# Transformer layer: windowed attention, test-time-trained fast weights, routed expert feed-forward

A Trainium2 kernel in raw Bass, and a series of changes to it. Each change is traced through the code, then its result is given.

The kernel handles four sequences of 256 tokens as eight tiles of 128 tokens, in the order given by `ORDER`. One list, `SCHEDULE`, interleaves the steps of attention, of the fast-weight update and of the expert feed-forward; every compute engine walks the same list and runs its own branch of each step. Semaphores that count one increment per step order the engines against each other, and `link` makes an engine wait for its own instruction through a chain semaphore. Small buffers have two slots chosen by `n % 2`, and the PSUM tensors `GU0`, `GU1`, `DN`, `SC`, `PT`, `OT`, `X` and `Y` are reused by many steps. The sync engine loads the weights and the packed parameters `par`, whose part `lrb` is the bias of the learning rate.

## The inputs

The reference program's inputs, by name, type and shape:

~~~text
L0_attn_hidden_states: float32 [4, 256, 256]
L0_attn_Wqkv: float32 [768, 256]
L0_attn_Wo: float32 [256, 256]
L0_attn_q_norm_w: float32 [256]
L0_attn_k_norm_w: float32 [256]
L0_attn_w0: float32 [4, 64, 64]
L0_attn_w1: float32 [4, 64, 64]
L0_attn_w2: float32 [4, 64, 64]
L0_attn_lr_w: float32 [12, 256]
L0_attn_lr_b: float32 [12]
L0_attn_qk_scale: float32 [256, 2]
L0_attn_qk_offset: float32 [256, 2]
L0_attn_ttt_norm_w: float32 [64]
L0_ffn_topk_idx: int32 [2, 128, 4]
L0_ffn_topk_weight: float32 [2, 128, 4]
L0_ffn_gate_weight: float32 [16, 176, 256]
L0_ffn_up_weight: float32 [16, 176, 256]
L0_ffn_down_weight: float32 [16, 256, 176]
~~~

## The kernel

This version passes the check below. Parts that the changes do not touch are left out, as marked.

~~~python
import math
from contextlib import ExitStack
import concourse.bass as bass
from concourse import mybir
F32 = mybir.dt.float32
BF16 = mybir.dt.bfloat16
I32 = mybir.dt.int32
ALU = mybir.AluOpType
ACT = mybir.ActivationFunctionType
AX = mybir.AxisListType
P = 128
B, S, D = 4, 256, 256
H, HD = 16, 16
NH, FD = 4, 64
E, I, TOPK = 16, 176, 4
DK = D // P
FT = E * I // P
NPAIR = NH // 2
VPAD = 16
NPAR = 6 * D + FD + 3 * NH
MASKED = -1.0e30
BASE_LR_INV = 0.001 + math.log(-math.expm1(-0.001))
ORDER = [(1, 0), (1, 1), (2, 0), (0, 0), (2, 1), (0, 1), (3, 0), (3, 1)]
NT = len(ORDER)
def unit_heads(t, u):
    return [2 * u, 2 * u + 1, 8 + 2 * u, 9 + 2 * u] if t == 0 else [2 * u, 2 * u + 1]
KV_SLOT = {1: 0, 2: 1, 0: 0, 3: 1}
UNITS = [4 if t == 0 else 8 for _, t in ORDER]
UBASE = [sum(UNITS[:n]) for n in range(NT + 1)]
def schedule():
    ffn = [[("G", f), ("G1", f)] + sum(
        ([("F", f, i)] + ([("D", f, i - 1)] if i else []) for i in range(FT)), [])
        + [("D", f, FT - 1), ("FE", f)] for f in range(2)]
    steps = [("L", 0), ("G", 0), ("P1", 0), ("G1", 0), ("P2", 0), ("C",), ("N", 0), ("N2", 0)]
    ffn1, ffn2 = ffn[0][2:], ffn[1]
    steps += ffn1[:8]
    ffn1 = ffn1[8:]
    steps += [("P3", 0), ("P4", 0)]
    for n in range(NT + 1):
        last, here, nxt = n - 1 >= 0, n < NT, n + 1 < NT
        misc = ([("L", n + 1)] if nxt else []) + ([("O0", n - 1), ("O1", n - 1)] if last else []) + ([("P1", n + 1)] if nxt else []) \
            + ([("Ta", n)] if here else []) + ([("O2", n - 1)] if last else []) \
            + ([("P2", n + 1)] if nxt else []) + ([("O3", n - 1)] if last else []) \
            + ([("Tb", n)] if here else []) + ([("N", n + 1)] if nxt else []) \
            + ([("Tc1", n)] if here else []) + ([("N2", n + 1), ("P3", n + 1)] if nxt else []) \
            + ([("Tc2", n)] if here else []) + ([("P4", n + 1)] if nxt else []) \
            + ([("Tc3", n)] if here else [])
        fill = []
        if n < 2:
            k = len(ffn1) // 3 if n == 0 else len(ffn1)
            fill, ffn1 = ffn1[:k], ffn1[k:]
        if n == 6:
            at = misc.index(("O3", n - 1)) + 1
            fill = [None] * 22 + ffn2[:14]
            ffn2 = ffn2[14:]
        if n == 7:
            fill, ffn2 = ffn2[:24], ffn2[24:]
        if n == 8:
            fill, ffn2 = ffn2, []
        units = UNITS[n] if here else 1
        slots = []
        for u in range(units):
            slots.append([])
        out = []
        for u in range(units):
# ... lines 66 to 68 left out
            while a or f:
# ... lines 70 to 73 left out
                if len(f) > len(a):
                    mix.append(f.pop(0))
            if here:
                half = len(mix) // 2
                out += [("S", n, u)] + mix[:half] + [("T", n, u)] + mix[half:] + [("V", n, u)]
# ... lines 79 to 82 left out
SCHEDULE = schedule()
def build(nc, x_d, wff_d, wqkv_d, wo_d, w02_d, w1_d, idx_d, topw_d, par_d, ident_d, mask_d, small_d, expand_d,
          out_d):
    ctx = ExitStack()
    with ctx:
        def sb(name, shape, dt=F32):
            return ctx.enter_context(nc.sbuf_tensor(name, shape, dt))
        def bank(name, dt=F32, n=512):
            return ctx.enter_context(nc.psum_tensor(name, [P, n], dt))
        def sem(name):
            return ctx.enter_context(nc.semaphore(name))
# ... lines 94 to 108 left out
        INIT = 2
# ... lines 110 to 192 left out
        GU = [bank("GU0"), bank("GU1")]
        DN = bank("DN")
        SC = bank("SC")
        PT = bank("PT")
        OT = bank("OT")
        X = bank("X")
        Y = bank("Y")
# ... lines 200 to 231 left out
        def heads(ap, n, w):
            return ap.rearrange("p (n w) -> p n w", n=n, w=w)
        def spread(ap, n, w):
            return ap.unsqueeze(2).broadcast_to([P, n, w])
        def w_old(n):
            b, t = ORDER[n]
            return INIT if t == 0 else KV_SLOT[b]
        block = ctx.enter_context(nc.Block())
        @block.sync
        def _(sp):
# ... lines 242 to 244 left out
            sp.dma_start(wqkv[:], wqkv_d).then_inc(l_wqkv, 16)
            sp.dma_start(par[:], par_d.partition_broadcast(P)).then_inc(l_par, 16)
            sp.dma_start(small[:], small_d).then_inc(l_small, 16)
            sp.dma_start(idx_i[:], idx_d).then_inc(l_route, 16)
# ... lines 249 to 253 left out
            for h in range(NH):
# ... lines 255 to 258 left out
                sp.dma_start(w1ho[rows, INIT, p, FD * a:FD * a + FD], w1_d[h, 1]).then_inc(l_init, 16)
            for i in range(1, FT // 2):
                sp.dma_start(wff[:, 2 * i:2 * i + 2, :], wff_d[:, 2 * i:2 * i + 2, :]).then_inc(l_wff[i], 16)
                if i == 2:
# ... lines 263 to 273 left out
        def _(pool):
            links = [0]
            def link(ins):
                links[0] += 1
                ins.then_inc(pool_chain, 1)
                pool.wait_ge(pool_chain, links[0])
            pool.memset(w02[:], 0.0).then_inc(zeroed, 1)
            pool.memset(w1oh[:], 0.0).then_inc(zeroed, 1)
            pool.memset(w1ho[:], 0.0).then_inc(zeroed, 1)
            pool.memset(vS[:, :, :, D:D + VPAD], 0.0).then_inc(consts, 1)
            link(pool.memset(halfc[:, 0:8], -0.5))
            link(pool.memset(halfc[:, 8:16], 0.5))
            pool.wait_ge(l_par, 16)
            pool.wait_ge(l_small, 16)
            link(pool.tensor_scalar(qknw[:, 0:D], qknw[:, 0:D], HD ** -0.5, None, ALU.mult))
            link(pool.tensor_scalar(scl, scl, 0.5, None, ALU.mult))
            link(pool.tensor_scalar(lrb, lrb, BASE_LR_INV, None, ALU.add))
            nw = qknw.rearrange("p (h k d) -> p h k d", k=2, d=8)
            for t in range(2):
                co = cosw[:, t].rearrange("p (h k d) -> p h k d", k=2, d=8)
                si_ = sinw[:, t].rearrange("p (h k d) -> p h k d", k=2, d=8)
                for k in range(2):
                    def angle(a):
                        return trig[:, t, a].unsqueeze(1).broadcast_to([P, 2 * H, 8])
                    pool.tensor_tensor(co[:, :, k], nw[:, :, k], angle(0), ALU.mult)
                    last = pool.tensor_tensor(si_[:, :, k], nw[:, :, 1 - k], angle(1 + k), ALU.mult)
            last.then_inc(trig_ready, 1)
            for step in SCHEDULE:
                kind, n = step[0], step[1] if len(step) > 1 else 0
                if kind == "L":
                    s = n % 2
                    pool.wait_ge(ln_stats, n + 1)
                    link(pool.tensor_scalar(lve[:, s:s + 1], lmv[:, s, 1:2], 1e-5, None, ALU.add))
                    pool.tensor_tensor(lrs[:, s:s + 1], lve[:, s:s + 1], halfc[:, 0:1], ALU.pow).then_inc(ln_rstd, 1)
                elif kind == "G":
                    pool.wait_ge(fstats, n + 1)
                    link(pool.tensor_scalar(fve[:], fmv[:, :, 1], 1e-5, None, ALU.add))
                    pool.tensor_tensor(frs[:], fve[:], halfc[:, 0:2], ALU.pow).then_inc(frstd, 1)
                elif kind == "F":
                    i = step[2]
                    m = n * FT + i
                    pool.wait_ge(gated, m + 1)
                    if m >= 3:
                        pool.wait_ge(down_done, m - 2)
                    if m == 0:
                        pool.wait_ge(coefx_ready, FT // 2)
                    pool.tensor_tensor(fh[:, m % 3], fb[:, m % 2], coefx[:, i], ALU.mult).then_inc(h_ready, 1)
                elif kind == "P2":
                    s, t = n % 2, ORDER[n][1]
                    pool.wait_ge(ss_ready, n + 1)
                    link(pool.tensor_scalar(msqk[:, s], ssqk[:, s], 1.0 / D, 1e-6, ALU.mult, ALU.add))
                    pool.tensor_tensor(rqk[:, s], msqk[:, s], halfc[:, 0:2], ALU.pow).then_inc(rqk_ready, 1)
                    pool.wait_ge(silu_ready, n + 1)
# ... lines 327 to 329 left out
                    link(pool.tensor_tensor(f1[:], s2[:], scl, ALU.mult))
                    pool.tensor_tensor(f2[:], f1[:], off, ALU.add).then_inc(f_ready, 1)
                    pool.wait_ge(qk_scaled, n + 1)
                    pool.wait_ge(f_ready, n + 1)
                    if n == 0:
                        pool.wait_ge(trig_ready, 1)
                    pool.tensor_tensor(rp1[:], qks[:], cosw[:, t], ALU.mult)
                    src = qks[:].rearrange("p (h k d) -> p h k d", k=2, d=8)
# ... lines 338 to 340 left out
                    link(pool.tensor_tensor(dst[:, :, 1], src[:, :, 0], tab[:, :, 1], ALU.mult))
                    pool.tensor_tensor(rope[:], rp1[:], rp2, ALU.add).then_inc(rope_ready, 1)
                elif kind == "N":
                    s = n % 2
# ... lines 345 to 355 left out
                    link(pool.tensor_tensor(lr[:, s], lz[:, 18], z[:, 2], ALU.add))
                    pool.tensor_scalar(lrh[:, s], lr[:, s, NH:2 * NH], 0.5, None, ALU.mult).then_inc(lr_ready, 1)
                elif kind == "Ta":
                    s = n % 2
                    pool.wait_ge(grads_ready, n + 1)
                    pool.wait_ge(lr_ready, n + 1)
                    if n >= 1:
# ... lines 363 to 375 left out
                elif kind == "Tc3":
                    pool.wait_ge(tt_ready, n + 1)
                    pool.tensor_tensor(heads(ttw[:], NH, FD), heads(tt[:], NH, FD),
                                       ttw_w.unsqueeze(1).broadcast_to([P, NH, FD]), ALU.mult).then_inc(ttw_ready, 1)
                elif kind == "O1":
                    pool.wait_ge(attn_ready, n + 1)
                    pool.wait_ge(ttw_ready, n + 1)
                    pool.tensor_tensor(yS[:], aS[:], ttw[:], ALU.add).then_inc(y_ready, 1)
        @block.scalar
        def _(act):
            links = [0]
            def link(ins):
                links[0] += 1
                ins.then_inc(act_chain, 1)
                act.wait_ge(act_chain, links[0])
            for step in SCHEDULE:
                kind, n = step[0], step[1] if len(step) > 1 else 0
                if kind == "C":
                    for i in range(0, FT // 2, 2):
                        act.wait_ge(coefx_psum, i + 1)
                        act.activation(coefx[:, 2 * i:2 * i + 2], heads(GU[i % 2][:], 2, D), ACT.Copy)\
                           .then_inc(coefx_ready, 1)
                        if i + 1 < FT // 2:
                            act.wait_ge(coefx_psum, i + 2)
                            act.activation(coefx[:, 2 * i + 2:2 * i + 4], heads(GU[1][:], 2, D), ACT.Copy)\
                               .then_inc(coefx_ready, 1)
                elif kind == "G1":
                    act.wait_ge(fxT_psum, n + 1)
# ... lines 404 to 477 left out
                elif kind == "O2":
                    act.wait_ge(yT_psum, n + 1)
                    act.activation(yT[:], heads(Y[:, 0:D], DK, P), ACT.Copy).then_inc(yT_ready, 1)
        @block.vector
        def _(dve):
            links = [0]
            def link(ins):
                links[0] += 1
                ins.then_inc(dve_chain, 1)
                dve.wait_ge(dve_chain, links[0])
# ... lines 488 to 491 left out
            for step in SCHEDULE:
# ... lines 493 to 531 left out
                elif kind == "F":
                    m = n * FT + step[2]
                    s, G = m % 2, GU[m % 2]
                    dve.wait_ge(fth_ready, m + 1)
                    if m >= 1:
                        dve.wait_ge(gated, m)
                    if m >= 2:
                        dve.wait_ge(h_ready, m - 1)
                    link(dve.scalar_tensor_tensor(fa[:], fth[:, s], 1.0, G[:, 0:D], ALU.add, ALU.mult))
                    dve.tensor_tensor(fb[:, s], fa[:], G[:, D:2 * D], ALU.mult).then_inc(gated, 1)
                elif kind == "FE":
                    dve.wait_ge(down_done, (n + 1) * FT)
                    x0 = xs[:, 0].rearrange("p t d -> p (t d)")
                    dve.tensor_tensor(x0, x0, DN[:], ALU.add).then_inc(ffn_added, 1)
                elif kind == "P1":
                    (b, t), s = ORDER[n], n % 2
                    dve.wait_ge(ln_rstd, n + 1)
                    if n >= 1:
                        dve.wait_ge(xnT_psum, n)
                    dve.tensor_scalar(xn[:], xs[:, b, t], lmv[:, s, 0:1], lrs[:, s:s + 1],
                                      ALU.subtract, ALU.mult).then_inc(xn_ready, 1)
                elif kind == "P2":
                    (b, t), s = ORDER[n], n % 2
                    dve.wait_ge(trig_ready, 1)
                    dve.wait_ge(th_ready, n + 1)
                    if n >= 1:
                        dve.wait_ge(f_ready, n)
                    dve.scalar_tensor_tensor(s2[:], th[:, 0:512], 1.0, qks[:], ALU.add, ALU.mult)
                    dve.scalar_tensor_tensor(s2v[:, s], th[:, 512:768], 1.0, vS[:, KV_SLOT[b], t, 0:D],
                                             ALU.add, ALU.mult)
                    link(dve.tensor_tensor(z[:, 0], z[:, 4], lrb, ALU.add))
                    dve.tensor_scalar(z[:, 2], z[:, 0], 0.0, None, ALU.max)
                    link(dve.tensor_scalar(z[:, 3], z[:, 0], -1.0, None, ALU.mult))
                    dve.tensor_tensor(z[:, 1], z[:, 0], z[:, 3], ALU.max).then_inc(silu_ready, 1)
                    dve.wait_ge(rqk_ready, n + 1)
                    dve.wait_ge(silu_ready, n + 1)
                    dve.tensor_scalar(qks[:, 0:D], qks[:, 0:D], rqk[:, s, 0:1], None, ALU.mult)
                    dve.tensor_scalar(qks[:, D:2 * D], qks[:, D:2 * D], rqk[:, s, 1:2], None, ALU.mult)\
                       .then_inc(qk_scaled, 1)
                elif kind == "N":
                    dve.wait_ge(sqf_ready, n + 1)
                    dve.tensor_reduce(ss8[:], heads(sqf[:], 2 * NH, FD), AX.X, ALU.add).then_inc(ss8_ready, 1)
                    dve.wait_ge(ez_ready, n + 1)
                    link(dve.tensor_scalar(z[:, 3], ez[:], 2.0, None, ALU.add))
                    dve.reciprocal(rz[:], z[:, 3]).then_inc(rz_ready, 1)
                elif kind == "N2":
                    s = n % 2
                    dve.wait_ge(nrm_ready, n + 1)
                    link(dve.tensor_scalar(inv8[:, 0], nrm[:], 1e-12, None, ALU.add))
                    link(dve.reciprocal(inv8[:, 1], inv8[:, 0]))
                    if n >= 1:
# ... lines 583 to 585 left out
                elif kind == "P3":
# ... lines 587 to 589 left out
                    for k in range(2):
                        last = dve.tensor_scalar(qTm[:, s, k], heads(Y[:, 0:D], 2, P), head_mask[:, k:k + 1], None,
                                                 ALU.mult)
                    last.then_inc(qkT_ready, 1)
                elif kind == "S":
                    nh = 4 if ORDER[n][1] == 0 else 2
                    q = UBASE[n] + step[2]
                    dve.wait_ge(scores_ready, q + 1)
                    dve.tensor_reduce(nmax[:, q % 2, 0:nh], heads(SC[:], nh, 512 // nh), AX.X, ALU.max, negate=True)\
                       .then_inc(nmax_ready, 1)
                elif kind == "T":
                    q = UBASE[n] + step[2]
                    if q % 2 == 0:
                        dve.wait_ge(pT_psum, q + 1)
                        if q >= 2:
                            dve.wait_ge(pv_done, q - 1)
                        dve.tensor_copy(pT[:, q % 2], PT[:]).then_inc(pT_ready, 1)
                elif kind == "O0":
                    dve.wait_ge(pv_done, UBASE[n + 1])
                    if n >= 1:
                        dve.wait_ge(attn_ready, n)
                    dve.reciprocal(rinv[:], rsum[:, n % 2])
                    dve.tensor_copy(oS[:], OT[:]).then_inc(oS_ready, 1)
                elif kind == "O1":
                    dve.wait_ge(o_psum, n + 1)
                    dve.wait_ge(oS_ready, n + 1)
                    if n >= 1:
                        dve.wait_ge(y_ready, n)
                    o = X[:].rearrange("p (h w) -> p h w", w=2 * HD)[:, :, 0:HD]
                    dve.tensor_tensor(heads(aS[:], H, HD), o, spread(rinv[:], H, HD), ALU.mult)\
                       .then_inc(attn_ready, 1)
                elif kind == "O3":
                    b, t = ORDER[n]
                    dve.wait_ge(wo_psum, n + 1)
                    dve.tensor_tensor(xs[:, b, t], xs[:, b, t], X[:, 0:D], ALU.add).then_inc(x2_ready, 1)
                elif kind == "Ta":
                    g = X[:].rearrange("p (h k d) -> p h k d", h=NPAIR, k=2)
                    gate, up, dh = g[:, :, 0], g[:, :, 1], heads(Y[:, 0:D], NPAIR, P)
                    dve.wait_ge(ta_ready, n + 1)
                    if n >= 1:
                        dve.wait_ge(dd_ready, n)
                        dve.wait_ge(tb_psum, n)
                    link(dve.tensor_scalar(sg[:], ta[:], 0.5, 0.5, ALU.mult, ALU.add))
                    link(dve.tensor_tensor(heads(si[:], NPAIR, P), heads(sg[:], NPAIR, P), gate, ALU.mult))
                    dve.tensor_tensor(heads(hid[:], NPAIR, P), heads(si[:], NPAIR, P), up, ALU.mult)
                    dve.tensor_tensor(heads(dhp[:], NPAIR, P), heads(si[:], NPAIR, P), dh, ALU.mult)
                    link(dve.tensor_tensor(heads(q1[:], NPAIR, P), gate, heads(si[:], NPAIR, P), ALU.subtract))
                    link(dve.scalar_tensor_tensor(q3[:], q1[:], 1.0, sg[:], ALU.add, ALU.mult))
                    link(dve.tensor_tensor(heads(tg[:], NPAIR, P), heads(q3[:], NPAIR, P), dh, ALU.mult))
                    dve.tensor_tensor(heads(dg[:], NPAIR, P), heads(tg[:], NPAIR, P), up, ALU.mult).then_inc(grads_ready, 1)
                elif kind == "Tb":
                    old, new, t = w_old(n), KV_SLOT[ORDER[n][0]], ORDER[n][1]
# ... lines 642 to 644 left out
                    for a in range(2):
                        rows = slice(FD * a, FD * a + FD)
                        c1 = slice(FD * a, FD * (a + 1))
                        dve.tensor_tensor(w02[rows, new, :, :, c1], w02[rows, old, :, :, c1],
                                          X[rows, :].rearrange("p (n k c) -> p n k c", n=NPAIR, k=2)[:, :, :, c1],
                                          ALU.add)
                        if t == 0:
                            dve.tensor_tensor(w1oh[rows, new, :, c1], w1oh[rows, old, :, c1],
                                              heads(Y[rows, D:2 * D], NPAIR, 2 * FD)[:, :, c1], ALU.add)
                        last = dve.tensor_tensor(w1ho[rows, new, :, c1], w1ho[rows, old, :, c1],
                                                 heads(Y[rows, 0:D], NPAIR, 2 * FD)[:, :, c1], ALU.add)
# ... lines 656 to 665 left out
                elif kind == "Tc2":
                    dve.wait_ge(sqo_ready, n + 1)
                    dve.tensor_reduce(ss4[:], heads(sqo[:], NH, FD), AX.X, ALU.add).then_inc(ss4_ready, 1)
                elif kind == "Tc3":
                    dve.wait_ge(r4_ready, n + 1)
                    if n >= 1:
                        dve.wait_ge(yT_psum, n)
                    dve.tensor_tensor(heads(tt[:], NH, FD), heads(Y[:, 0:D], NH, FD), spread(r4[:], NH, FD), ALU.mult)\
                       .then_inc(tt_ready, 1)
        @block.tensor
        def _(pe):
            def wait_all(*pairs):
                for s, v in pairs:
                    pe.wait_ge(s, v)
            pe.wait_ge(l_ident, 16)
            for step in SCHEDULE:
                kind, n = step[0], step[1] if len(step) > 1 else 0
                if kind == "C":
# ... lines 684 to 690 left out
                    for i in range(FT):
                        j = i // 2
                        if i % 2 == 0 and j >= 2:
                            pe.wait_ge(coefx_ready, j - 1)
                        mm = pe.matmul(GU[j % 2][:, (i % 2) * D:(i % 2 + 1) * D], expand[:, i * P:(i + 1) * P],
                                       coefT[:], start=True, stop=True)
                        if i % 2:
                            mm.then_inc(coefx_psum, 1)
                elif kind == "G1":
                    pe.wait_ge(fxn_ready, n + 1)
                    if n:
                        pe.wait_ge(gated, n * FT)
                    for t in range(2):
                        for k in range(DK):
# ... lines 705 to 707 left out
                elif kind == "F":
                    i = step[2]
                    m = n * FT + i
                    if i == 0:
                        pe.wait_ge(fxT_ready, n + 1)
                        if n == 0:
                            pe.wait_ge(coefx_ready, FT // 2)
                    if n == 0:
                        pe.wait_ge(l_wff[i // 2], 16)
# ... lines 717 to 723 left out
                elif kind == "D":
                    i = step[2]
                    m = n * FT + i
                    pe.wait_ge(h_ready, m + 1)
                    if i == 0 and n:
                        pe.wait_ge(ffn_added, n)
                    for t in range(2):
                        mm = pe.matmul(DN[:, t * D:(t + 1) * D], fh[:, m % 3, t * P:(t + 1) * P],
                                       wff[:, i, 2 * D:3 * D], start=(i == 0 and t == 0), stop=(i == FT - 1),
                                       skip_group_check=True)
                    mm.then_inc(down_done, 1)
                elif kind == "P1":
                    pe.wait_ge(xn_ready, n + 1)
                    if n >= 2:
                        pe.wait_ge(attn_ready, n - 1)
                    elif n == 1:
                        pe.wait_ge(fvT_ready, 1)
                    for k in range(DK):
                        mm = pe.transpose(X[:, k * P:(k + 1) * P], xn[:, k * P:(k + 1) * P], ident[:])
                    mm.then_inc(xnT_psum, 1)
                elif kind == "P2":
                    s = n % 2
                    pe.wait_ge(xnT_ready, n + 1)
                    if n == 0:
                        pe.wait_ge(l_wqkv, 16)
                    else:
                        pe.wait_ge(grads_ready, n)
                    if n >= 2:
                        pe.wait_ge(yT_ready, n - 1)
                    for k in range(DK):
                        pe.matmul(X[:], xnT[:, k], wqkv[:, k, 0:512], start=(k == 0), stop=(k == DK - 1))
                    for k in range(DK):
                        mm = pe.matmul(Y[:, 0:D + 3 * NH], xnT[:, k], wqkv[:, k, 512:], start=(k == 0),
                                       stop=(k == DK - 1))
                    mm.then_inc(qkv_ready, 1)
                elif kind == "P3":
                    s = n % 2
                    pe.wait_ge(fn_ready, n + 1)
                    if n == 0:
                        pe.wait_ge(qkv_sb, 1)
                    else:
                        wait_all((hq_ready, n), (w_updated, n))
                    for j in range(4):
                        mm = pe.transpose(X[:, j * P:(j + 1) * P], fn[:, j * P:(j + 1) * P], ident[:])
# ... lines 768 to 773 left out
                    pe.wait_ge(fT_ready, n + 1)
                    for j in range(NPAIR):
                        mm = pe.transpose(X[:, j * P:(j + 1) * P], s2v[:, n % 2, j * P:(j + 1) * P],
                                          ident[:])
                    mm.then_inc(fvT_psum, 1)
                elif kind == "S":
                    (b, t), u, s = ORDER[n], step[2], n % 2
                    q = UBASE[n] + u
                    nh = 4 if t == 0 else 2
                    w = 512 // nh
                    if u == 0:
                        pe.wait_ge(qkT_ready, n + 1)
                        pe.wait_ge(masks_ready, 1)
                    if q:
                        pe.wait_ge(exp_done, q)
                    added = mask[:, t * P:t * P + w].unsqueeze(1).broadcast_to([P, nh, w])
                    pe.matmul(SC[:], identb[:], added, start=True, stop=False, skip_group_check=True)
                    for a, h in enumerate(unit_heads(t, u)):
                        c, j, par_ = h // 8, (h % 8) // 2, h % 2
                        rows = slice(32 * j, 32 * j + 32)
                        mm = pe.matmul(SC[:, a * w:(a + 1) * w], qTm[rows, s, par_, c], kT[rows, KV_SLOT[b], c, 0:w],
                                       start=False, stop=(a == nh - 1), skip_group_check=True)
                    mm.then_inc(scores_ready, 1)
                elif kind == "T":
                    q = UBASE[n] + step[2]
                    pe.wait_ge(exp_done, q + 1)
                    if q:
                        pe.wait_ge(pT_ready, q)
                    for j in range(4):
                        mm = pe.transpose(PT[:, j * P:(j + 1) * P], pS[:, q % 2, j * P:(j + 1) * P], ident[:])
                    mm.then_inc(pT_psum, 1)
                elif kind == "V":
# ... lines 806 to 808 left out
                    if u == 0:
                        pe.wait_ge(qkv_sb, n + 1)
                        pe.wait_ge(consts, 1)
                        if n:
                            pe.wait_ge(oS_ready, n)
                    for a, h in enumerate(unit_heads(t, u)):
                        g, j = h // 4, h % 4
                        for k in range(t + 1):
                            mm = pe.matmul(OT[32 * j:32 * j + 32, g * P:(g + 1) * P], vS[:, KV_SLOT[b], k, HD * h:HD * h + 32],
                                           pT[:, q % 2, (a * (t + 1) + k) * P:(a * (t + 1) + k + 1) * P],
                                           start=(k == 0), stop=(k == t))
                    mm.then_inc(pv_done, 1)
                elif kind == "O1":
                    pe.wait_ge(oS_ready, n + 1)
                    if n + 1 < NT:
                        pe.wait_ge(fvT_ready, n + 2)
                    else:
# ... lines 826 to 829 left out
                elif kind == "O2":
                    pe.wait_ge(y_ready, n + 1)
                    if n + 1 < NT:
                        pe.wait_ge(grads_ready, n + 2)
                    else:
                        pe.wait_ge(tt_ready, n + 1)
                    for k in range(DK):
                        mm = pe.transpose(Y[:, k * P:(k + 1) * P], yS[:, k * P:(k + 1) * P], ident[:])
                    mm.then_inc(yT_psum, 1)
                elif kind == "O3":
                    pe.wait_ge(yT_ready, n + 1)
                    if n + 2 < NT:
                        pe.wait_ge(qkv_sb, n + 3)
                    elif n + 1 < NT:
                        pe.wait_ge(grads_ready, n + 2)
                    else:
                        pe.wait_ge(attn_ready, n + 1)
                    if n == 0:
                        pe.wait_ge(l_wo, 16)
# ... lines 849 to 851 left out
                elif kind == "Ta":
# ... lines 853 to 860 left out
                    else:
                        pe.wait_ge(attn_ready, n)
                    if n:
                        pe.wait_ge(tt_ready, n)
                    else:
                        pe.wait_ge(qkT_ready, 1)
                    for p in range(NPAIR):
                        pe.matmul(X[:, p * D:(p + 1) * D], fT[:, 2 + p], w02[:, old, p], start=True, stop=True)
# ... lines 869 to 871 left out
                elif kind == "Tb":
                    s, t = n % 2, ORDER[n][1]
                    pe.wait_ge(dd_ready, n + 1)
                    if n:
                        pe.wait_ge(x2_ready, n)
                    if n + 1 < NT:
                        pe.wait_ge(qkv_sb, n + 2)
                    else:
                        pe.wait_ge(yT_ready, n)
                    for p in range(NPAIR):
                        cols = slice(p * P, (p + 1) * P)
# ... lines 883 to 889 left out
                    new = KV_SLOT[ORDER[n][0]]
                    pe.wait_ge(w_updated, n + 1)
                    for p in range(NPAIR):
                        for k in range(2):
                            mm = pe.matmul(X[:, p * D + k * P:p * D + (k + 1) * P], w02[:, new, p, k], fT[:, p],
                                           start=True, stop=True)
                    mm.then_inc(gq_psum, 1)
                elif kind == "Tc2":
                    pe.wait_ge(hq_ready, n + 1)
                    if n + 1 < NT:
                        pe.wait_ge(qkT_ready, n + 2)
                    for p in range(NPAIR):
                        mm = pe.matmul(Y[:, p * P:(p + 1) * P], hqT[:, p], w1ho[:, KV_SLOT[ORDER[n][0]], p], start=True, stop=True)
                    mm.then_inc(oi_psum, 1)
def kernel(**inputs):
    import numpy as np
    import concourse.bacc as bacc
    from concourse.bass_utils import run_bass_kernel_spmd
    def get(name):
        return np.asarray(inputs[name])
    f32 = np.float32
    gate = get("L0_ffn_gate_weight").reshape(E * I, D).T.reshape(DK, P, FT, P)
    up = get("L0_ffn_up_weight").reshape(E * I, D).T.reshape(DK, P, FT, P)
    down = get("L0_ffn_down_weight").transpose(0, 2, 1).reshape(FT, P, D)
    wff = np.concatenate([gate[0], gate[1], up[0], up[1], down.transpose(1, 0, 2)], axis=2)
    wqkv = np.concatenate([get("L0_attn_Wqkv"), get("L0_attn_lr_w")], axis=0).T
    wqkv = wqkv.reshape(DK, P, 3 * D + 3 * NH).transpose(1, 0, 2)
    wo = get("L0_attn_Wo").T.reshape(DK, P, D).transpose(1, 0, 2)
    w0, w1, w2 = get("L0_attn_w0"), get("L0_attn_w1"), get("L0_attn_w2")
    w02 = np.stack([w0.transpose(0, 2, 1), w2.transpose(0, 2, 1)], axis=2)
    w1s = np.stack([w1, w1.transpose(0, 2, 1)], axis=1)
    par = np.concatenate([
        get("L0_attn_q_norm_w"), get("L0_attn_k_norm_w"), get("L0_attn_qk_scale").T.reshape(-1),
        get("L0_attn_qk_offset").T.reshape(-1), get("L0_attn_ttt_norm_w"), get("L0_attn_lr_b")])
    idx = get("L0_ffn_topk_idx").reshape(2, P, TOPK).transpose(1, 0, 2)
    topw = get("L0_ffn_topk_weight").reshape(2, P, TOPK).transpose(1, 0, 2)
    inv_freq = (1.0 / f32(500000.0) ** (np.arange(0, HD, 2, dtype=f32) / f32(HD))).astype(f32)
    ang = (np.arange(S, dtype=f32)[:, None] * inv_freq[None, :]).astype(f32)
    cos, sin = np.cos(ang).astype(f32), np.sin(ang).astype(f32)
    trig = np.stack([cos, -sin, sin], axis=1).reshape(2, P, 3, 8).transpose(1, 0, 2, 3).reshape(P, 48)
    part = np.arange(P)
    parity = (part // HD) % 2
    small = np.concatenate([trig, np.stack([parity == 0, parity == 1], 1), np.tile(np.arange(E), (P, 1))], axis=1)
    qi, kj = part[:, None], part[None, :]
    causal = np.where(kj <= qi, 0.0, MASKED)
    before = np.where(kj > qi, 0.0, MASKED)
    mask = np.concatenate([causal, before, causal], axis=1)
    quarter = np.uint16(0x3E80)
    expand = np.tile(quarter * (np.arange(E)[:, None] == (np.arange(E * I) // I)[None, :]), (3, 1)).astype(np.uint16)
    arrays = {
        "x": get("L0_attn_hidden_states"), "wff": wff, "wqkv": wqkv, "wo": wo, "w02": w02, "w1": w1s, "idx": idx,
        "topw": topw, "par": par, "ident": np.eye(P), "mask": mask, "small": small, "expand": expand,
    }
    ints = {"idx", "expand"}
    arrays = {k: np.ascontiguousarray(v if k in ints else v.astype(f32, copy=False)) for k, v in arrays.items()}
    nc = bacc.Bacc("TRN2", target_bir_lowering=False, num_devices=1)
    aps = [nc.dram_tensor(k + "_dram", v.shape, mybir.dt.from_np(v.dtype), kind="ExternalInput").ap() for k, v in arrays.items()]
    aps.append(nc.dram_tensor("out", (B, S, D), F32, kind="ExternalOutput").ap())
    build(nc, *aps)
    r = run_bass_kernel_spmd(nc, [{k + "_dram": v for k, v in arrays.items()}], core_ids=[0])
    return r.results[0]["out"]
~~~

## The check

Each version is built for the chip and then run in the instruction-level simulator with its race detector on. The run must end, and the outputs must be finite and agree with the reference within bounds. A version can fail by a data race (a PSUM bank conflict among them), a semaphore race, a deadlock, NaN or inf, wrong values, a read of memory that it has not written, or a refusal by the build. The simulator fills memory that was never written with NaN and refuses most reads of bytes that still belong to an earlier tile.

## Change 1, to the kernel above

~~~diff
--- before.py
+++ after.py
@@ -44,7 +44,7 @@
             + ([("Tb", n)] if here else []) + ([("N", n + 1)] if nxt else []) \
             + ([("Tc1", n)] if here else []) + ([("N2", n + 1), ("P3", n + 1)] if nxt else []) \
             + ([("Tc2", n)] if here else []) + ([("P4", n + 1)] if nxt else []) \
-            + ([("Tc3", n)] if here else [])
+            + ([("L", n + 2)] if n + 2 < NT else []) + ([("Tc3", n)] if here else [])
         fill = []
         if n < 2:
             k = len(ffn1) // 3 if n == 0 else len(ffn1)
@@ -287,7 +287,6 @@
             pool.wait_ge(l_small, 16)
             link(pool.tensor_scalar(qknw[:, 0:D], qknw[:, 0:D], HD ** -0.5, None, ALU.mult))
             link(pool.tensor_scalar(scl, scl, 0.5, None, ALU.mult))
-            link(pool.tensor_scalar(lrb, lrb, BASE_LR_INV, None, ALU.add))
             nw = qknw.rearrange("p (h k d) -> p h k d", k=2, d=8)
             for t in range(2):
                 co = cosw[:, t].rearrange("p (h k d) -> p h k d", k=2, d=8)
~~~

The schedule gains an `("L", n + 2)` entry before `("Tc3", n)`, and the pool no longer adds `BASE_LR_INV` to `lrb`. Two things are to be checked: whether `lrb` still carries `BASE_LR_INV` when `P2` adds it to `z[:, 4]`, and whether each write of `lmv` and `lrs` is ordered against their readers by the `ln_stats` and `ln_rstd` counts.

The host packs the raw `L0_attn_lr_b` into `par`, and the removed line was the only printed use of `BASE_LR_INV`, about -6.907. `P2` therefore forms `z[:, 0]` from `z[:, 4]` and the raw bias alone. That is a fault of values, which shows only when the finished outputs are compared.

Iteration 0 ends `misc` with `("L", 2)`, `("Tc3", 0)`, and iteration 1 opens it with `("L", 2)` again. Both runs have s = 0 on the pool. The first writes `lve[:, 0:1]`, links, and lets its `ALU.pow` read that column into `lrs` and raise `ln_rstd` to 3. The second finds `ln_stats` at 3 already and rewrites `lve[:, 0:1]`.

The `pow` is outside `link`, the pool's `Tc3` waits only for `tt_ready`, and the printed waiter for the third `ln_rstd`, `("P1", 2)`, comes after the second `("L", 2)`. Nothing orders the read of `lve` before the write, a data race. The second `pow` also rewrites `lrs[:, 0:1]` unordered against `("P1", 2)`, but it is linked behind the `lve` write and is met later.

Verdict: it fails with a data race.

Result: the version failed with a data race.

~~~text
RaceCondition: Single-core race (core 0)
WRITE(lve) without proper synchronization with prior op READ(lve) which is Pool instruction #106, but this WRITE is only synchronized with Pool instructions through #105.
Prior Instruction I-303 :  PL TensorTensor wait:S[pool_chain]>=55 out=[dt.float32@lrs_set:[[2, 128], [1, 1]]] in=[dt.float32@lve_set:[[2, 128], [1, 1]], dt.float32@halfc_set:[[16, 128], [1, 1]]] op=AluOpType.pow  update:S[ln_rstd]++1
Current Instruction I-310 :  PL TensorScalarPtr wait:S[ln_stats]>=3 out=[dt.float32@lve_set:[[2, 128], [1, 1]]] in=[dt.float32@lmv_set+1:[[4, 128], [1, 1]], 0.00001] op0=AluOpType.add reverse0=False op1=AluOpType.bypass reverse1=False apply_transpose=False is_tensor_scalar_addr=False is_scalar_tensor_tensor=False is_tensor_tensor_scan=False negate_second_output=False  update:S[pool_chain]++1
~~~

## Change 2, to the kernel above

~~~diff
--- before.py
+++ after.py
@@ -552,7 +552,6 @@
                                       ALU.subtract, ALU.mult).then_inc(xn_ready, 1)
                 elif kind == "P2":
                     (b, t), s = ORDER[n], n % 2
-                    dve.wait_ge(trig_ready, 1)
                     dve.wait_ge(th_ready, n + 1)
                     if n >= 1:
                         dve.wait_ge(f_ready, n)
@@ -613,8 +612,7 @@
                 elif kind == "O1":
                     dve.wait_ge(o_psum, n + 1)
                     dve.wait_ge(oS_ready, n + 1)
-                    if n >= 1:
-                        dve.wait_ge(y_ready, n)
+                    dve.wait_ge(ttw_ready, n + 1)
                     o = X[:].rearrange("p (h w) -> p h w", w=2 * HD)[:, :, 0:HD]
                     dve.tensor_tensor(heads(aS[:], H, HD), o, spread(rinv[:], H, HD), ALU.mult)\
                        .then_inc(attn_ready, 1)
~~~

On the vector engine, `P2` loses its `trig_ready` wait, and `O1` waits on `ttw_ready` at `n + 1` instead of `y_ready` at `n`. Two things are to be checked: whether the pool's update of `lrb` is ordered before the first `P2` reads it, and whether `ttw_ready` at `n + 1` implies that the pool has finished reading the previous `aS`.

The pool adds `BASE_LR_INV` to `lrb` inside `link`, so it goes on only when `pool_chain` has counted that addition. Its `("L", 0)` comes after the setup and raises `ln_rstd` to 1. The list begins `("L", 0), ("G", 0), ("P1", 0), ("G1", 0), ("P2", 0)`, and the vector engine's `P1` has `dve.wait_ge(ln_rstd, n + 1)`. By the first `P2` the addition is complete, and so is the load of `small`, for which the pool waits before that addition. The tables `cosw` and `sinw` are read by the pool, which keeps its own `trig_ready` wait.

The vector engine's `O1` writes `aS`; the pool's `O1` reads it and raises `y_ready`, to n for the previous tile. The tensor engine's `("O2", n - 1)` waits for that n and raises `yT_psum` to n. The vector engine's `("Tc3", n)` waits for `yT_psum` at n before it raises `tt_ready` to `n + 1`, and the pool's `("Tc3", n)` waits for that before it raises `ttw_ready` to `n + 1`.

So `ttw_ready` at `n + 1` lies behind the old read of `aS`. `("Tc3", n)` stands one iteration before `("O1", n)`, so the wait closes no circle.

Verdict: it passes the check.

Result: the version passed the check.

## Change 3, to the kernel above

~~~diff
--- before.py
+++ after.py
@@ -552,7 +552,7 @@
                                       ALU.subtract, ALU.mult).then_inc(xn_ready, 1)
                 elif kind == "P2":
                     (b, t), s = ORDER[n], n % 2
-                    dve.wait_ge(trig_ready, 1)
+                    dve.wait_ge(l_par, 16)
                     dve.wait_ge(th_ready, n + 1)
                     if n >= 1:
                         dve.wait_ge(f_ready, n)
~~~

The vector engine's `P2` waits for the load of `par` through `l_par` instead of for the pool's `trig_ready`. Two things are to be checked: whether the pool's in-place addition of `BASE_LR_INV` to `lrb` is ordered before `P2` adds `lrb` to `z[:, 4]`, and whether every other pool result that the vector engine reads from there on is ordered by a remaining wait.

The one DMA into `par` raises `l_par` by 16, so `dve.wait_ge(l_par, 16)` covers the load but not the pool's addition. That addition stands in the setup inside `link`, and the pool passes it only when `pool_chain` has counted it. The pool's `("L", 0)` follows and raises `ln_rstd` to 1. On the vector engine `("P1", 0)` stands before `("P2", 0)` in the printed list and has `dve.wait_ge(ln_rstd, n + 1)`, which asks for that 1. When `P2` first reads `lrb`, the addition is therefore complete, and the pool writes `lrb` nowhere else in the printed code.

Of the setup's other results, `qknw`, `scl`, `halfc`, `cosw` and `sinw` feed pool instructions, and the pool's own `P2` keeps `pool.wait_ge(trig_ready, 1)` at n = 0 for the tables; the zeros of `w02`, `w1oh`, `w1ho` and `vS` have the counts `zeroed` and `consts`. What the vector engine takes from the pool step by step has its own count: `lrs` comes behind `ln_rstd` at `n + 1`, and `rqk` behind `rqk_ready` at `n + 1`. The reuse of `fb` waits for `h_ready` at `m - 1`. None of these leaned on `trig_ready`.

Verdict: it passes the check.

Result: the version passed the check.
